# A change to a kernel

A Trainium2 kernel in raw Bass. Each change is traced through the code before it is run; then its result is given, and at the end why.

## The inputs

The reference program's inputs, by name, type and shape:

~~~text
x: float32 [8, 128, 512]
ctx_4096: float32 [8, 128, 512]
L0_ffn_weight: float32 [512, 512]
L0_ffn_bias: float32 [512]
L1_xattn_Wq: float32 [512, 4096]
L1_xattn_bq: float32 [4096]
L1_xattn_Wkv: float32 [512, 2048]
L1_xattn_bkv: float32 [2048]
L1_xattn_Wo: float32 [4096, 512]
L1_xattn_bo: float32 [512]
L1_ffn_W_base: float32 [512, 512]
L1_ffn_b_base: float32 [512]
L1_ffn_W_gate: float32 [8, 512]
L1_ffn_W_thr: float32 [512]
L1_ffn_b_thr: float32 [1]
L1_ffn_A_w: float32 [8, 16, 512]
L1_ffn_B_w: float32 [8, 512, 16]
L2_xattn_Wt: float32 [128, 128]
L2_xattn_Wp: float32 [128, 128]
L2_xattn_Wg: float32 [128, 128]
L2_xattn_Wz: float32 [128, 16]
L2_xattn_gn_w: float32 [128]
L2_xattn_gn_b: float32 [128]
L2_ffn_up: float32 [16, 32, 128]
L2_ffn_down: float32 [16, 128, 32]
L2_ffn_perm: int32 [512]
L3_xattn_Wq: float32 [4096, 512]
L3_xattn_Wk: float32 [1024, 512]
L3_xattn_Wv: float32 [1024, 512]
L3_xattn_Wd: float32 [512, 4096]
L3_ffn_w1: float32 [1376, 512]
L3_ffn_w2: float32 [1376, 512]
L3_ffn_w3: float32 [512, 1376]
~~~

## The kernel

This version passes the check below. Parts that the changes do not touch are left out, as marked.

~~~python
from contextlib import ExitStack
import numpy as np
import concourse.bass as bass
from concourse import mybir
ALU = mybir.AluOpType
ACT = mybir.ActivationFunctionType
AX = mybir.AxisListType
F32, F32R, I32 = mybir.dt.float32, mybir.dt.float32r, mybir.dt.int32
P = 128
D = 512
K_CH = D // P
N_BATCH = 8
HEAD_DIM = 128
# ... lines 14 to 19 stand in the diff
        self.sem, self.names, self.at = sem, list(names), 0
# ... lines 21 to 24 left out
    def value(self, name, k):
# ... lines 26 to 30 left out
def product(pe, out, lhs, rhs, first=True, last=True):
# ... lines 32 to 38 left out
    for _ in range(iterations):
# ... lines 40 to 45 left out
class Norm:
    def __init__(self, sb, name):
        self.stats = sb(name + "_stats", [P, 2, 6])
        self.mv = sb(name + "_mean_var", [P, 2, 2])
        self.var, self.rstd, self.tmp = (sb(name + x, [P, 2]) for x in ("_var", "_rstd", "_tmp"))
# ... lines 51 to 66 left out
def dft_matrices():
# ... lines 68 to 88 left out
    vob[L - 1] -= s.sum(0)
# ... lines 90 to 96 stand in the diff
        sem = lambda name: stack.enter_context(nc.semaphore("a_" + name))
# ... lines 98 to 102 left out
        ident = sb("ident", [P, P])
# ... lines 104 to 126 left out
        s_x, s_ctx, apart = sem("x"), sem("ctx"), sem("apart")
# ... lines 128 to 132 left out
        dve_s = Steps(sem("dve"), both("xn") + both("prod") + [(n, j) for j in (0, 1) for n in ("neg", "w")] + both("wT")
                      + [(n, j) for j in (0, 1) for n in ("we", "wo")] + both("x1") + both("xn2") + both("xT") + both("x2")
                      + both("xn3") + both("resid") + both("xnT"))
# ... lines 136 to 146 stand in the diff
                v = s.value((name, j), k) - len(s.names)
                if isinstance(v, int) and v <= 0:
# ... lines 149 to 154 stand in the diff
            with eng.Fori(1, PAIRS) as k:
                emit(k)
        @block.sync
        def _(sp):
            for dst, src in ((raw_dft, w["dft"]), (raw_w8, w["w8"]), (ident, w["ident"]), (bias8, w["bias8"].broadcast_to([P, D]))):
                sp.dma_start(dst[:], src).then_inc(s_const, 16)
            def emit(k):
                waits_before(sp, k, ("dve", "x1", 1))
# ... lines 163 to 169 stand in the diff
            pool.tensor_scalar(dft[:, 0], raw_dft[:], 1.0, 0.0, ALU.mult, ALU.add)
# ... lines 171 to 176 stand in the diff
                for j in (0, 1):
                    waits(pool, k, ("act", "xs", j))
                    pool_s.done(pool.tensor_tensor(xs[:, 1, j], xn[:, j], xs[:, 0, j], ALU.subtract), ("xs", j))
                for j in (0, 1):
                    waits(pool, k, ("dve", "prod", j))
# ... lines 182 to 187 stand in the diff
                        pool_s.done(pool.tensor_tensor(tsum[:, part], t1[:, part], t2[:, part], ALU.add), (n, j))
                        waits(pool, k, ("act", n, j))
                        pool_s.done(pool.tensor_tensor(prod[:, 1, part], tsum[:, part], prod[:, 0, part], ALU.subtract), (n + "low", j))
# ... lines 191 to 196 stand in the diff
            pe.wait_ge(s_const, 64)
            pe.wait_ge(s_bc, 1)
            pe.transpose(ps[0:1, 6, 0:P], wmax[:], ident[:]).then_inc(s_bc, 1)
# ... lines 200 to 260 left out
        def _(act):
            def emit(k):
# ... lines 263 to 297 left out
                for j in (0, 1):
                    waits(act, k, ("pe", "xnT", j), apart_for=True)
                    dst = xnT[:, 0, :, bass.ds(2 * P * k + j * P, P)]
# ... lines 301 to 303 left out
        def _(dve):
# ... lines 305 to 308 left out
            dve.tensor_reduce(wmax[:], raw_w8[:], AX.XY, ALU.max, apply_absolute_value=True).then_inc(s_bc, 1)
            dve.wait_ge(s_bc, 2)
            dve.tensor_reduce(wmax_all[0:1, :], ps[0:1, 6, 0:P], AX.X, ALU.max).then_inc(s_bc, 1)
# ... lines 312 to 317 left out
            dve.tensor_scalar(raw_w8[:], raw_w8[:], w8_inv[:], ROUND, ALU.mult, ALU.add)
            dve.drain()
# ... lines 320 to 326 stand in the diff
                    waits(dve, k, ("pe", "q", j), ("act", "vb", j))
                    dve.tensor_tensor(t1[:, j], ps[:, 4], spec[:, j, 0], ALU.mult)
                    dve_s.done(dve.tensor_tensor(t2[:, j], ps[:, 5], spec[:, j, 1], ALU.mult), ("prod", j))
                for j in (0, 1):
                    waits(dve, k, ("pe", "corr", j), apart_for=True)
# ... lines 332 to 381 left out
                for j in (0, 1):
                    dve_s.done(dve.tensor_copy(resid[:, bass.ds(2 * k + j, 1)].rearrange("p a d -> p (a d)"), x2[:, j]), ("resid", j))
                for j in (0, 1):
# ... lines 385 to 392 stand in the diff
    units = n_groups * N_BATCH
    scale = float(HEAD_DIM) ** -0.5
    HALF = 4
    with ExitStack() as stack:
        sb = lambda name, shape, dt=F32: stack.enter_context(nc.sbuf_tensor(tag + name, shape, dt))
        ps = lambda name, shape: stack.enter_context(nc.psum_tensor(tag + name, shape, F32))
        sem = lambda name: stack.enter_context(nc.semaphore(tag + name))
# ... lines 400 to 416 left out
        ident = sb("ident", [P, P])
# ... lines 418 to 438 left out
        s_apart = sem("apart")
        s_xb = sem("xb")
        pe_s, pe_t, pe_q, pe_kv, pe_o, pe_pv = (sem("pe_" + x) for x in ("s", "t", "q", "kv", "o", "pv"))
        act_t, act_e, act_q, act_kv, act_o = (sem("act_" + x) for x in ("t", "e", "q", "kv", "o"))
# ... lines 443 to 456 stand in the diff
            return k * N_BATCH + c if isinstance(k, int) else c
# ... lines 458 to 467 left out
        def kv_before(c, k):
            return k * 4 + 2 * (c // HALF + 1) + (0, 0, 1, 1)[c % HALF]
# ... lines 470 to 473 left out
        block = stack.enter_context(nc.Block())
        @block.sync
        def _(sp):
            for dst, src in ([(ident, w["ident"])]
                             + ([(bq, w["bq"]), (bk, w["bk"]), (bv, w["bv"]), (bo, w["bo"].broadcast_to([P, D]))] if biased else [])
# ... lines 479 to 485 stand in the diff
                        sp.wait_ge(s_wq, g * 4 + (j - 1))
# ... lines 487 to 494 left out
                for j in range(n_heads):
                    if started or j >= 2:
# ... lines 497 to 504 stand in the diff
            def pool_wait(s, value):
                pool.wait_ge(s, value)
                if not isinstance(value, int):
                    pool.sem_inc(s_apart, 1)
            def split(dst_hi, dst_lo, raw, done, static=True):
# ... lines 510 to 514 left out
                pool.tensor_tensor(dst_lo, raw, dst_hi, ALU.subtract).then_inc(done, 1)
            def q_split(j, n_raw):
                pool_wait(s_rawq[j % 2], n_raw * 32 + 16 * (j // 2 + 1))
                split(wq[:, 0, j], wq[:, 1, j], raw_q[:, j % 2], s_wq)
            def k_split(n_raw):
                pool_wait(s_rawk, n_raw * 16 + 16)
                split(wk[:, 0], wk[:, 1], raw_k[:], s_wk)
            def v_split(n_raw):
                pool_wait(s_rawv, n_raw * 16 + 16)
                split(wv[:, 0], wv[:, 1], raw_v[:], s_wv)
            def o_split(j, n_raw, parity):
# ... lines 526 to 530 left out
                split(hi, lo, raw_o[:, j % 2], s_wo, isinstance(parity, int))
            def rope_sum(n_before, read, n_read):
                pool.wait_ge(s_rot, n_before + 1)
                pool.wait_ge(read, n_read)
                pool.tensor_tensor(roped[:], rot_a[:], rot_b[:], ALU.add).then_inc(s_sum, 1)
            if biased:
                pool.wait_ge(s_const, 16 * n_const)
                for b in range(N_BATCH):
                    i = pool.tensor_tensor(resid[:, b], resid[:, b], bo[:], ALU.add)
                i.then_inc(s_xb, 1)
            for j in range(n_heads):
                q_split(j, 0)
            k_split(0)
            v_split(0)
            for j in range(n_heads):
                o_split(j, 0, 0)
            def emit(c, k):
                i = c % HALF
# ... lines 549 to 558 left out
                if next_weights_at(c, k):
# ... lines 560 to 562 left out
                    if i == 1:
                        pool.wait_ge(pe_kv, kv_before(c, k) + 1)
                        k_split(g_next)
                    if i == 3:
                        pool.wait_ge(pe_kv, kv_before(c, k) + 1)
                        v_split(g_next)
                        if unit(c, k) >= N_BATCH or not isinstance(k, int):
# ... lines 570 to 576 stand in the diff
                terms = [(a, b) for l, r in zip(lhs, rhs) for a, b in ((l[0], r[0]), (l[0], r[1]), (l[1], r[0]))]
# ... lines 578 to 582 left out
            def bank_read(c, k, job):
                i = c % HALF
                if (job, i) == ("q", 1):
                    if unit(c, k) > 0:
                        pe.wait_ge(dve_kv, kv_before(c, k))
# ... lines 588 to 591 left out
                elif (job, i) == ("q", 3):
                    pe.wait_ge(dve_kv, kv_before(c, k))
# ... lines 594 to 702 left out
        def _(dve):
# ... lines 704 to 707 left out
            def rotate(bank, n_done):
                src = ps_job[:, bank].rearrange("p (b t) -> p b t", b=HALF)
                both = lambda t, lo, hi: t[lo:hi].unsqueeze(1).broadcast_to([hi - lo, HALF, P])
                if not (isinstance(n_done, int) and n_done == 0):
                    dve.wait_ge(s_sum, n_done)
# ... lines 713 to 718 stand in the diff
                if valid(c, k, 0):
# ... lines 720 to 726 left out
                    else:
# ... lines 728 to 736 stand in the diff
                if valid(c, k, 0):
                    dve.wait_ge(act_e, count(c, k))
                    dve.reciprocal(recip[:, c % 2], sums[:, c % 2])
                    dve.drain()
                    dve.tensor_tensor(prob[:, c % 2], prob[:, c % 2], recip[:, c % 2].unsqueeze(2).broadcast_to([P, n_heads, P]),
                                      ALU.mult).then_inc(dve_n, 1)
                if jobs_at(c, k):
                    dve.wait_ge(act_q, job_count(c, k))
                    if rope:
                        low(qT[:, nhalf, 1, i], roped[:], qT[:, nhalf, 0, i]).then_inc(dve_q, 1)
# ... lines 747 to 749 left out
                    if i == 1:
                        if rope:
                            dve.wait_ge(pe_kv, kv_before(c, k) + 1)
                            rotate(0, rots + 1)
                            dve.wait_ge(act_kv, kv_before(c, k) + 1)
                            low(kT[:, nhalf, 1], roped[:], kT[:, nhalf, 0]).then_inc(dve_kv, 1)
                        else:
                            dve.wait_ge(act_kv, kv_before(c, k) + 1)
                            low(kT[:, nhalf, 1], ps_job[:, 0].rearrange("p (b t) -> p b t", b=HALF), kT[:, nhalf, 0], job_bias(c, k, "k")).then_inc(dve_kv, 1)
                    if i == 3:
                        dve.wait_ge(act_kv, kv_before(c, k) + 1)
                        low(vv[:, nhalf, 1], ps_job[:, 1].rearrange("p (b t) -> p b t", b=HALF), vv[:, nhalf, 0]).then_inc(dve_kv, 1)
                if valid(c, k, 2):
# ... lines 763 to 776 stand in the diff
    H2 = 16
    with ExitStack() as stack:
        sb = lambda name, shape, dt=F32: stack.enter_context(nc.sbuf_tensor("c_" + name, shape, dt))
        sem = lambda name: stack.enter_context(nc.semaphore("c_" + name))
# ... lines 781 to 787 left out
        group_ones, ident = sb("group_ones", [P, P]), sb("ident", [P, P])
# ... lines 789 to 792 left out
        s_const, s_setup, s_pick, s_set2, s_zero, s_x, s_ctx, apart = (sem(n) for n in ("const", "setup", "pick", "product", "zero", "x", "ctx", "apart"))
# ... lines 794 to 799 left out
        dve_s = Steps(sem("dve"), both("xn") + both("xT") + [("gneg", 0)] + both("hw") + both("hT") + both("x1") + both("xn2")
                      + both("p") + [("row", 0), ("affine", 0)] + both("x2") + both("xn3") + both("xT2") + both("xp")
# ... lines 802 to 812 stand in the diff
                v = s.value((name, j), k) - len(s.names)
                if isinstance(v, int) and v <= 0:
                    continue
                eng.wait_ge(s.sem, v)
            if apart_for and not isinstance(k, int):
                eng.sem_inc(apart, 1)
        with ExitStack() as once:
            tmp = lambda name, shape, dt=F32: once.enter_context(nc.sbuf_tensor("c_" + name, shape, dt))
            raw = tmp("raw", [P, 2, 2048])
# ... lines 822 to 833 left out
            def _(sp):
# ... lines 835 to 864 left out
            def _(pe):
                pe.wait_ge(s_const, 16 * n_const)
                pe.matmul(ps[:, 0, 0:P], wt_raw[:], wz_raw[:], start=True, stop=True).then_inc(s_set2, 1)
                pe.wait_ge(s_set2, 3)
                pe.wait_ge(s_pick, 1)
                pe.wait_ge(s_setup, len(staged))
            @setup.scalar
            def _(act):
                act.wait_ge(s_const, 16 * n_const)
                act.wait_ge(s_set2, 1)
                act.copy(wm[:, 0], ps[:, 0, 0:P]).then_inc(s_set2, 1)
            @setup.vector
            def _(dve):
                dve.wait_ge(s_const, 16 * n_const)
                dve.tensor_scalar(thr_b[:], thr_b[:], -1.0, None, ALU.mult)
                dve.tensor_copy(perm_row[:], perm_row_i[:])
                dve.tensor_copy(perm_col[:], perm_col_i[:])
                dve.drain()
                for c in range(K_CH):
                    dve.tensor_scalar(pick[:, c], perm_row[:], iota_col[:, c:c + 1], None, ALU.is_equal)
                    i = dve.tensor_scalar(pickT[:, c], iota_row[:], perm_col[:, c:c + 1], None, ALU.is_equal)
                i.then_inc(s_pick, 1)
                dve.wait_ge(s_set2, 2)
                dve.tensor_tensor(wm[:, 1], ps[:, 0, 0:P], wm[:, 0], ALU.subtract).then_inc(s_set2, 1)
# ... lines 889 to 908 left out
# ... lines 909 to 914 stand in the diff
            with eng.Fori(1, PAIRS) as k:
                emit(k)
        @block.sync
        def _(sp):
# ... lines 919 to 928 stand in the diff
                for j in (0, 1):
                    waits(pool, k, ("act", "xs", j))
                    pool_s.done(pool.tensor_tensor(xs[:, 1, j], xn[:, j], xs[:, 0, j], ALU.subtract), ("xs", j))
# ... lines 932 to 937 stand in the diff
                        pool_s.done(pool.tensor_tensor(acts[:, 1, 4 * r:4 * r + 4], act_f[:, r % 2], acts[:, 0, 4 * r:4 * r + 4], ALU.subtract), (f"up{r}", j))
            loop(pool, emit)
        @block.tensor
        def _(pe):
            def emit(k):
                chunk = lambda c: slice(c * P, (c + 1) * P)
                def turn(step, bank, src, before=()):
                    for j in (0, 1):
                        waits(pe, k, ("dve", step[1], j))
                        waits_before(pe, k, *before)
                        for c in range(4):
                            i = pe.transpose(ps[:, bank + j, chunk(c)], src[:, j, chunk(c)], ident[:])
                        pe_s.done(i, (step[0], j))
# ... lines 951 to 998 left out
        def _(act):
            def emit(k):
# ... lines 1001 to 1042 left out
                for j in (0, 1):
                    waits(act, k, ("pe", "xnT", j), apart_for=True)
                    act_s.done(act.copy(xnT[:, 0, :, bass.ds(2 * P * k + j * P, P)], four(ps[:, j])), ("xnT", j))
# ... lines 1046 to 1052 stand in the diff
                    for j in (0, 1):
                        waits(dve, k, ("act", step, j), **kw)
# ... lines 1055 to 1157 left out
                norm.emit(dve, [x[:, j] for j in (0, 1)], xn_of, lambda i, j: dve_s.done(i, ("xn4", j)))
# ... lines 1159 to 1252 stand in the diff
    NH = (HID + P - 1) // P
    HALF = 4
    rows = [min(P, HID - P * c) for c in range(NH)]
    with ExitStack() as stack:
        sb = lambda name, shape, dt=F32: stack.enter_context(nc.sbuf_tensor("e_" + name, shape, dt))
        sem = lambda name: stack.enter_context(nc.semaphore("e_" + name))
        w1 = sb("w1", [P, 2, K_CH, HID], F32R)
        w2 = sb("w2", [P, 2, K_CH, HID], F32R)
        w3 = sb("w3", [P, 2, NH, D], F32R)
        ps = stack.enter_context(nc.psum_tensor("e_ps", [P, 8, 512], F32))
        ident = sb("ident", [P, P])
        s_in, s_id, s_t, s_hi, s_lo = [sem(f"in{i}") for i in range(3)], sem("id"), sem("t"), sem("hi"), sem("lo")
        jobs = [(m, c) for m in (0, 1) for c in range(NH)] + [(2, c) for c in range(NH)]
        with ExitStack() as once:
# ... lines 1267 to 1269 left out
            def _(sp):
                sp.dma_start(ident[:], ident_dram).then_inc(s_id, 16)
                for n, (m, c) in enumerate(jobs):
# ... lines 1273 to 1275 left out
                    if m < 2:
                        src = (w1d, w2d)[m][c * P:c * P + r, :]
                        sp.dma_start(nat[0:r, n % 3], src).then_inc(s_in[n % 3], 16)
                    else:
                        src = w3d.rearrange("(q p) h -> p q h", p=P)[:, :, c * P:c * P + r]
                        sp.dma_start(nat[:, n % 3].rearrange("p (q h) -> p q h", q=4)[:, :, 0:r], src).then_inc(s_in[n % 3], 16)
            @block.tensor
            def _(pe):
# ... lines 1284 to 1301 left out
            def _(act):
                for n, (m, c) in enumerate(jobs):
                    act.wait_ge(s_t, n + 1)
                    dst, src = views(n, m, c, 0)
                    act.copy(dst, src).then_inc(s_hi, 1)
            @block.vector
            def _(dve):
                for n, (m, c) in enumerate(jobs):
                    dve.wait_ge(s_hi, n + 1)
                    lo, src = views(n, m, c, 1)
                    dve.tensor_tensor(lo, src, views(n, m, c, 0)[0], ALU.subtract).then_inc(s_lo, 1)
# ... lines 1313 to 1316 left out
        pe_h, pe_o, act_g, act_h, dve_h, dve_l, dve_x, s_out = (sem(n) for n in ("pe_h", "pe_o", "act_g", "act_h", "dve_h", "dve_l", "dve_x", "out"))
        block = stack.enter_context(nc.Block())
        @block.sync
        def _(sp):
            with sp.Fori(0, 2) as k:
                for b in range(HALF):
                    sp.wait_ge(dve_x, k * HALF + (b + 2))
                    sp.dma_start(out[bass.ds(HALF * k + b, 1)].rearrange("a p d -> (a p) d"), res[:, b]).then_inc(s_out, 16)
            sp.wait_ge(s_out, 1 + 16 * 2 * HALF)
# ... lines 1326 to 1350 left out
        def _(act):
            with act.Fori(0, 2) as k:
                for c in range(NH + 1):
                    if c < NH:
                        r = rows[c]
                        act.wait_ge(pe_h, k * NH + (c + 1))
                        act.activation(silu_g[0:r, c % 2], ps[0:r, 2 * (c % 2)], ACT.Silu).then_inc(act_g, 1)
                        act.wait_ge(dve_h, k * NH + (c + 1))
                        act.copy(hs[0:r, c % 2, 0], hid[0:r, c % 2]).then_inc(act_h, 1)
# ... lines 1360 to 1376 left out
def load_context(nc, tag, ctxT, src):
    with ExitStack() as stack:
        raw = stack.enter_context(nc.sbuf_tensor(tag + "raw", [P, K_CH, 1024], F32))
        s_in = [stack.enter_context(nc.semaphore(tag + f"in{c}")) for c in range(K_CH)]
        s_hi = stack.enter_context(nc.semaphore(tag + "hi"))
        block = stack.enter_context(nc.Block())
        @block.sync
        def _(sp):
            for c in range(K_CH):
                sp.dma_start(raw[:, c], src[:, c]).then_inc(s_in[c], 16)
        @block.scalar
        def _(act):
            for c in range(K_CH):
                act.wait_ge(s_in[c], 16)
                act.copy(ctxT[:, 0, c], raw[:, c]).then_inc(s_hi, 1)
        @block.vector
        def _(dve):
            for c in range(K_CH):
                dve.wait_ge(s_hi, c + 1)
                dve.tensor_tensor(ctxT[:, 1, c], raw[:, c], ctxT[:, 0, c], ALU.subtract)
def norm_and_turn(nc, tag, resid, xnT, ident_dram):
    with ExitStack() as stack:
        sb = lambda name, shape, dt=F32: stack.enter_context(nc.sbuf_tensor(tag + name, shape, dt))
        sem = lambda name: stack.enter_context(nc.semaphore(tag + name))
        ident, xn = sb("ident", [P, P]), sb("xn", [P, 4, D])
        norm = Norm(sb, "norm")
        ps = stack.enter_context(nc.psum_tensor(tag + "ps", [P, 4, 512], F32))
        s_id, s_xn, s_t, s_hi, s_lo = (sem(n) for n in ("id", "xn", "t", "hi", "lo"))
        block = stack.enter_context(nc.Block())
        four = lambda t: t.rearrange("p (c t) -> p c t", c=K_CH)
        @block.sync
        def _(sp):
            sp.dma_start(ident[:], ident_dram).then_inc(s_id, 16)
        @block.tensor
        def _(pe):
            pe.wait_ge(s_id, 16)
            for b in range(N_BATCH):
                pe.wait_ge(s_xn, b + 1)
                if b >= 4:
                    pe.wait_ge(s_lo, b - 3)
                for c in range(K_CH):
                    i = pe.transpose(ps[:, b % 4, c * P:(c + 1) * P], xn[:, b % 4, c * P:(c + 1) * P], ident[:])
                i.then_inc(s_t, 1)
        @block.scalar
        def _(act):
            for b in range(N_BATCH):
                act.wait_ge(s_t, b + 1)
                act.copy(xnT[:, 0, :, b * P:(b + 1) * P], four(ps[:, b % 4])).then_inc(s_hi, 1)
        @block.vector
        def _(dve):
            for b in range(0, N_BATCH + 2, 2):
                if b < N_BATCH:
                    if b >= 4:
                        dve.wait_ge(s_t, b - 2)
                    norm.emit(dve, [resid[:, b + j] for j in (0, 1)], [xn[:, (b + j) % 4] for j in (0, 1)], lambda i, j: i.then_inc(s_xn, 1))
                    dve.drain()
                if b >= 2:
                    for j in (b - 2, b - 1):
                        dve.wait_ge(s_hi, j + 1)
# ... lines 1436 to 1457 stand in the diff
    I = {name: np.asarray(a) for name, a in inputs.items()}
# ... lines 1459 to 1478 left out
    arrays = {
# ... lines 1480 to 1494 left out
        "down": I["L2_ffn_down"].reshape(4, 4, P, 32).transpose(2, 0, 1, 3),
# ... lines 1496 to 1502 stand in the diff
    for name, a in arrays.items():
# ... lines 1504 to 1508 left out
    four_layers(nc, {
        "ident": d["ident"], "ctxT": d["ctxT"], "layer0": d, "layer12": d,
# ... lines 1511 to 1517 stand in the diff
~~~

## The check

Each version is built for the chip and then run in the instruction-level simulator with its race detector on. The run must end, and the outputs must be finite and agree with the reference within bounds. A version can fail by a data race, a semaphore race, a deadlock, NaN or inf, wrong values, a read of memory that it has not written, or a refusal by the build. The simulator fills memory that was never written with NaN and refuses most reads of bytes that still belong to an earlier tile. The race detector takes semaphore waits and drains, with what follows from them, as order. Queue order serves between TensorE's matmuls and transposes, except in the row-tile case below; on another engine it does not order a compute instruction's write after an earlier compute instruction's read, whatever the distance. It also counts as data races, when nothing orders them, two engines on one PSUM bank and 32-partition quadrant, reads included; two matmuls from different row tiles of one tiling mode into one bank and quadrant; and two Pool instructions in which different Q7 cores both read or both write the same 16 partitions, the cores being counted from each operand's start partition. A wait on an engine's compute instruction covers its earlier compute instructions. Most reads of SBUF or PSUM bytes last written under another tensor's name are refused, padding included.

## Change 1, to the kernel above

~~~diff
--- before.py
+++ after.py
@@ -14,6 +14,7 @@
 N_KV = 8
 GROUP = 4
 HIDDEN = 1376
+CODE_TILES = 35
 EPS = 1e-5
 class Steps:
     def __init__(self, sem, names):
@@ -90,7 +91,108 @@
     iodd = np.where(imag, s, c).T * (2.0 / (2 * L))
     mats = [qa, qb, va, vb, voa, vob, woa, wob, icorr, ieven, iodd]
     return np.ascontiguousarray(np.stack(mats, 1).astype(np.float32))
-def correlation_and_quantized_ffn(nc, resid, xnT, w):
+NF4_CODE = [-1.0, -0.6961928009986877, -0.5250730514526367, -0.39491748809814453, -0.28444138169288635,
+            -0.18477343022823334, -0.09105003625154495, 0.0, 0.07958029955625534, 0.16093020141124725,
+            0.24611230194568634, 0.33791524171829224, 0.44070982933044434, 0.5626170039176941, 0.7229568362236023, 1.0]
+class CodeTiles:
+    BLOCK = 64
+    def __init__(self, nc, stack, name, codes, worker, first, per_pass, passes):
+        self.src, self.dst = codes
+        self.on_pool = worker == "pool"
+        self.first, self.per_pass, self.total = first, per_pass, per_pass * passes
+        sb = lambda n, shape: stack.enter_context(nc.sbuf_tensor(name + n, shape, F32))
+        sem = lambda n: stack.enter_context(nc.semaphore(name + n))
+        nb = D // self.BLOCK
+        self.v, self.u = sb("v", [P, nb, self.BLOCK]), sb("u", [P, nb, self.BLOCK])
+        if self.on_pool:
+            self.step = sb("step", [P, nb, self.BLOCK])
+        self.absmax, self.inv, self.zero = sb("absmax", [P, nb]), sb("inv", [P, nb]), sb("zero", [P, nb])
+        self.s_in, self.s_scaled, self.s_coded, self.s_out, self.apart = (sem(n) for n in ("in", "scaled", "coded", "out", "apart"))
+        code = np.array(NF4_CODE, np.float32)
+        self.bounds = [float(b) for b in (code[:-1] + code[1:]) * np.float32(0.5)]
+        self.rises = [float(r) for r in code[1:] - code[:-1]]
+        self.queues = {}
+    def _wide(self, t):
+        return t[:].unsqueeze(2).broadcast_to([P, D // self.BLOCK, self.BLOCK])
+    def _rows(self, t, n):
+        rows = t[bass.ds((n + self.first) * P, P)] if not isinstance(n, int) else t[(n + self.first) * P:(n + self.first + 1) * P]
+        return rows.rearrange("p (n b) -> p n b", b=self.BLOCK)
+    def _load(self, sp, n):
+        sp.dma_start(self.v[:], self._rows(self.src, n)).then_inc(self.s_in, 16)
+    def start(self, sp):
+        sp.sem_inc(self.s_out, 1)
+        self._load(sp, 0)
+    def turn(self, sp, k, i):
+        n = k * self.per_pass + i
+        sp.wait_ge(self.s_coded, n + 1)
+        sp.dma_start(self._rows(self.dst, n), self.u[:]).then_inc(self.s_out, 16)
+        self._load(sp, n + 1)
+    def finish(self, sp):
+        sp.wait_ge(self.s_out, 16 * self.total + 1)
+        sp.wait_ge(self.s_in, 16 * (self.total + 1))
+    def _wait(self, eng, s, value):
+        eng.wait_ge(s, value)
+        if not isinstance(value, int):
+            eng.sem_inc(self.apart, 1)
+    def _scale(self, dve, n):
+        def part_1():
+            self._wait(dve, self.s_in, 16 * (n + 1))
+            dve.tensor_reduce(self.absmax[:], self.v[:], AX.X, ALU.max, apply_absolute_value=True)
+            dve.drain()
+            dve.tensor_scalar(self.zero[:], self.absmax[:], 0.0, None, ALU.is_equal)
+            dve.drain()
+            dve.tensor_tensor(self.inv[:], self.absmax[:], self.zero[:], ALU.add)
+            dve.drain()
+            dve.reciprocal(self.inv[:], self.inv[:])
+            dve.drain()
+        def part_2():
+            dve.tensor_tensor(self.v[:], self.v[:], self._wide(self.inv), ALU.mult).then_inc(self.s_scaled, 1)
+        return [part_1, part_2]
+    def _code(self, eng, n):
+        def first():
+            self._wait(eng, self.s_scaled, n + 1)
+            self._wait(eng, self.s_out, 16 * n + 1)
+            eng.tensor_scalar(self.u[:], self.v[:], self.bounds[14], self.rises[14], ALU.is_gt, ALU.mult)
+            eng.drain()
+        def rise(r):
+            eng.tensor_scalar(self.u[:], self.u[:], r, None, ALU.add)
+            eng.drain()
+        def bracket(b):
+            eng.scalar_tensor_tensor(self.u[:], self.v[:], b, self.u[:], ALU.is_gt, ALU.mult)
+            eng.drain()
+        def step(b, r):
+            eng.tensor_scalar(self.step[:], self.v[:], b, r, ALU.is_gt, ALU.mult)
+            eng.drain()
+        def add():
+            eng.tensor_tensor(self.u[:], self.u[:], self.step[:], ALU.add)
+            eng.drain()
+        def minus_one():
+            eng.tensor_scalar(self.u[:], self.u[:], 1.0, -1.0, ALU.mult, ALU.add)
+            eng.drain()
+        def unscale():
+            eng.tensor_tensor(self.u[:], self.u[:], self._wide(self.absmax), ALU.mult).then_inc(self.s_coded, 1)
+        def last():
+            eng.scalar_tensor_tensor(self.u[:], self.u[:], -1.0, self._wide(self.absmax), ALU.add, ALU.mult).then_inc(self.s_coded, 1)
+        ops = [first]
+        if self.on_pool:
+            for r, b in zip(self.rises[13::-1], self.bounds[13::-1]):
+                ops += [lambda r=r, b=b: step(b, r), add]
+            return ops + [minus_one, unscale]
+        for r, b in zip(self.rises[13::-1], self.bounds[13::-1]):
+            ops += [lambda r=r: rise(r), lambda b=b: bracket(b)]
+        return ops + [last]
+    def begin(self, eng, k, scale=False, code=False):
+        ops = []
+        for i in range(self.per_pass):
+            n = k * self.per_pass + i
+            ops += (self._scale(eng, n) if scale else []) + (self._code(eng, n) if code else [])
+        self.queues[id(eng)] = ops
+    def fill(self, eng, steps=10 ** 6):
+        ops = self.queues.get(id(eng), [])
+        while ops and steps:
+            ops.pop(0)()
+            steps -= 1
+def correlation_and_quantized_ffn(nc, resid, xnT, w, codes, tiles):
     NAMES = ["qa", "qb", "va", "vb", "voa", "vob", "woa", "wob", "icorr", "ieven", "iodd"]
     with ExitStack() as stack:
         sb = lambda name, shape, dt=F32: stack.enter_context(nc.sbuf_tensor("a_" + name, shape, dt))
@@ -136,11 +238,12 @@
         pool_s = Steps(sem("pool"), both("cs") + both("xs") + [(n, j) for j in (0, 1) for n in ("psum", "plow")]
                        + [(n, j) for j in (0, 1) for n in ("we", "welow", "wo", "wolow")] + both("x1b"))
         steps = {"pe": pe_s, "act": act_s, "dve": dve_s, "pool": pool_s}
-        def waits(eng, k, *names, apart_for=False):
+        def wait_for(eng, k, *names, apart_for=False):
             for who, name, j in names:
                 eng.wait_ge(steps[who].sem, steps[who].value((name, j), k))
             if apart_for and not isinstance(k, int):
                 eng.sem_inc(apart, 1)
+        waits = wait_for
         def waits_before(eng, k, *names):
             for who, name, j in names:
                 s = steps[who]
@@ -149,6 +252,7 @@
                     continue
                 eng.wait_ge(s.sem, v)
         PAIRS = N_BATCH // 2
+        streams = {who: CodeTiles(nc, stack, "a_n_" + who, codes, who, *tile, PAIRS) for who, tile in tiles.items()}
         block = stack.enter_context(nc.Block())
         def loop(eng, emit):
             emit(0)
@@ -163,7 +267,13 @@
                 sp.dma_start(x_in[:], w["x"][bass.ds(2 * k, 2)].rearrange("b p d -> p b d")).then_inc(s_x, 16)
                 waits_before(sp, k, ("act", "cs", 1), ("pool", "cs", 1))
                 sp.dma_start(ctx_in[:], w["ctx"][bass.ds(2 * k, 2)].rearrange("b p d -> p b d")).then_inc(s_ctx, 16)
+                for st in streams.values():
+                    st.turn(sp, k, 0)
+            for st in streams.values():
+                st.start(sp)
             loop(sp, emit)
+            for st in streams.values():
+                st.finish(sp)
         @block.gpsimd
         def _(pool):
             pool.wait_ge(s_const, 64)
@@ -171,6 +281,8 @@
             pool.drain()
             pool.tensor_tensor(dft[:, 1], raw_dft[:], dft[:, 0], ALU.subtract).then_inc(s_setup, 1)
             def emit(k):
+                for who, st in streams.items():
+                    st.begin(pool, k, code=who == "pool")
                 for j in (0, 1):
                     waits(pool, k, ("act", "cs", j))
                     pool_s.done(pool.tensor_tensor(cs[:, 1, j], ctx_in[:, j], cs[:, 0, j], ALU.subtract), ("cs", j))
@@ -182,6 +294,8 @@
                     pool_s.done(pool.tensor_tensor(tsum[:, j], t1[:, j], t2[:, j], ALU.add), ("psum", j))
                     waits(pool, k, ("act", "prod", j))
                     pool_s.done(pool.tensor_tensor(prod[:, 1, j], tsum[:, j], prod[:, 0, j], ALU.subtract), ("plow", j))
+                if "pool" in streams:
+                    streams["pool"].fill(pool, 16)
                 for j in (0, 1):
                     for n, part in (("we", 0), ("wo", 1)):
                         waits(pool, k, ("dve", n, j))
@@ -191,6 +305,8 @@
                 for j in (0, 1):
                     waits(pool, k, ("dve", "x1", j))
                     pool_s.done(pool.tensor_tensor(x1b[:, j], x1[:, j], bias8[:], ALU.add), ("x1b", j))
+                if "pool" in streams:
+                    streams["pool"].fill(pool)
             loop(pool, emit)
         @block.tensor
         def _(pe):
@@ -320,7 +436,13 @@
             dve.tensor_scalar(raw_w8[:], raw_w8[:], ROUND, 127.0, ALU.subtract, ALU.min)
             dve.drain()
             dve.tensor_scalar(w8[:], raw_w8[:], -127.0, None, ALU.max).then_inc(s_bc, 1)
+            def waits(eng, k, *names, apart_for=False):
+                for st in streams.values():
+                    st.fill(dve, 2)
+                wait_for(eng, k, *names, apart_for=apart_for)
             def emit(k):
+                for who, st in streams.items():
+                    st.begin(dve, k, scale=True, code=who == "dve")
                 dve.wait_ge(s_x, k * 16 + 16)
                 norm.emit(dve, [x_in[:, j] for j in (0, 1)], [xn[:, j] for j in (0, 1)], lambda i, j: dve_s.done(i, ("xn", j)))
                 for j in (0, 1):
@@ -385,8 +507,10 @@
                     waits(dve, k, ("act", "xnT", j), apart_for=True)
                     sl = bass.ds(2 * P * k + j * P, P)
                     dve_s.done(dve.tensor_tensor(xnT[:, 1, :, sl], ps[:, 4 + j].rearrange("p (c t) -> p c t", c=K_CH), xnT[:, 0, :, sl], ALU.subtract), ("xnT", j))
+                for st in streams.values():
+                    st.fill(dve)
             loop(dve, emit)
-def grouped_attention(nc, tag, resid, xnT, ctxT, w, tables):
+def grouped_attention(nc, tag, resid, xnT, ctxT, w, tables, codes=None, tiles=None):
     rope = tables is not None
     biased = w.get("bq") is not None
     n_groups, n_heads = w["wq"].shape[0], w["wq"].shape[1]
@@ -443,14 +567,19 @@
         dve_m, dve_t, dve_n, dve_q, dve_kv, dve_x, dve_o = (
             sem("dve_" + x) for x in ("m", "t", "n", "q", "kv", "x", "o"))
         s_rot, s_sum = sem("rot"), sem("sum")
-        def kv_before(c, k):
-            return k * 4 + 2 * (c // HALF + 1) + (0, 0, 1, 1)[c % HALF]
-        def schedule(eng, emit):
+        tiles = tiles or {}
+        streams = {who: CodeTiles(nc, stack, tag + "n_" + who, codes, who, *tile, n_groups - 2) for who, tile in tiles.items()}
+        def schedule(eng, emit, begin=None):
             for n in range(-HALF, HALF):
                 emit(n, 0)
             with eng.Fori(0, n_groups - 2) as k:
+                if begin:
+                    begin(k)
                 for c in range(HALF, HALF + N_BATCH):
                     emit(c, k)
+                for st in streams.values():
+                    if id(eng) in st.queues:
+                        st.fill(eng)
             for c in range(HALF, units + 2 - N_BATCH * (n_groups - 2)):
                 emit(c, n_groups - 2)
         def unit(c, k):
@@ -479,7 +608,7 @@
                              + ([(cosT, tables[0]), (sinT, tables[1]), (mask, tables[2])] if rope else [])):
                 sp.dma_start(dst[:], src).then_inc(s_const, 16)
             def loads(g):
-                started = not isinstance(g, int)
+                started = not isinstance(g, int) or g > 0
                 group = lambda name: w[name][bass.ds(g, 1)]
                 for j in range(n_heads):
                     if started or j >= 2:
@@ -497,8 +626,17 @@
                         sp.wait_ge(s_wo, g * 4 + (j - 1))
                     sp.dma_start(raw_o[:, j % 2], group("wo")[:, j].rearrange("a d n -> (a d) n")).then_inc(s_rawo[j % 2], 16)
             loads(0)
-            with sp.Fori(1, n_groups) as g:
+            for st in streams.values():
+                st.start(sp)
+            loads(1)
+            loads(2)
+            with sp.Fori(3, n_groups) as g:
                 loads(g)
+                for st in streams.values():
+                    st.turn(sp, g - 3, 0)
+            for st in streams.values():
+                st.turn(sp, n_groups - 3, 0)
+                st.finish(sp)
             sp.wait_ge(s_const, 16 * n_const)
         @block.gpsimd
         def _(pool):
@@ -570,7 +708,9 @@
                             pool.wait_ge(pe_o, count(c, k, 4))
                         for j in range(n_heads):
                             o_split(j, g_next, g_next % 2)
-            schedule(pool, emit)
+                if "pool" in streams:
+                    streams["pool"].fill(pool, 6 if (c // HALF) % 2 else 2)
+            schedule(pool, emit, lambda k: [st.begin(pool, k, code=who == "pool") for who, st in streams.items()])
         @block.tensor
         def _(pe):
             def product(out, lhs, rhs):
@@ -713,6 +853,9 @@
                 dve.tensor_tensor(rot_a[:], src, both(cosT, 0, P), ALU.mult)
                 dve.tensor_tensor(rot_b[64:128], src[0:64], both(sinT, 0, 64), ALU.mult)
                 dve.tensor_tensor(rot_b[0:64], src[64:128], both(sinT, 64, P), ALU.mult).then_inc(s_rot, 1)
+            def background(steps=1):
+                for st in streams.values():
+                    st.fill(dve, steps)
             def emit(c, k):
                 i, nhalf = c % HALF, (c // HALF + 1) % 2
                 rots = rots_before(c, k)
@@ -728,9 +871,11 @@
                         dve.tensor_reduce(negmax[:, c % 2], ps_s[:, c % 2], AX.X, ALU.max, negate=True)
                     dve.drain()
                     dve.tensor_scalar(negmax[:, c % 2], negmax[:, c % 2], scale, None, ALU.mult).then_inc(dve_m, 1)
+                background()
                 if valid(c, k, 1):
                     dve.wait_ge(act_t, count(c, k, 1))
                     low(probT[:, 1], ps_t[:], probT[:, 0]).then_inc(dve_t, 1)
+                background()
                 if jobs_at(c, k) and rope:
                     dve.wait_ge(pe_q, job_count(c, k))
                     rotate(BANK_Q[i], rots)
@@ -763,14 +908,16 @@
                     dve.wait_ge(pe_o, count(c, k, 2))
                     x_b = resid[:, (c - 2) % 8]
                     dve.tensor_tensor(x_b, ps_o[:, c % 2], x_b, ALU.add).then_inc(dve_x, 1)
+                background()
                 if valid(c, k, 1):
                     dve.wait_ge(act_o, count(c, k, 1))
                     low(oT[:, 1], ps_v[:], oT[:, 0], v_bias(c, k)).then_inc(dve_o, 1)
+                background(2)
             if biased:
                 dve.wait_ge(s_xb, 1)
             dve.wait_ge(s_const, 16 * n_const)
-            schedule(dve, emit)
-def expert_group_and_permuted_ffn(nc, resid, xnT, w):
+            schedule(dve, emit, lambda k: [st.begin(dve, k, scale=True, code=who == "dve") for who, st in streams.items()])
+def expert_group_and_permuted_ffn(nc, resid, xnT, w, codes, tiles):
     E, R = 8, 16
     GATES = E + 1
     NL = E * R + GATES + 1
@@ -802,11 +949,12 @@
                       + [(n, j) for j in (0, 1) for n in ("up0", "up1", "up2", "up3", "yT")] + both("x3") + both("xn4") + both("resid") + both("xnT"))
         pool_s = Steps(sem("pool"), both("cs") + both("xs") + both("x1c") + [(n, j) for j in (0, 1) for n in ("up0", "up1", "up2", "up3")])
         steps = {"pe": pe_s, "act": act_s, "dve": dve_s, "pool": pool_s}
-        def waits(eng, k, *names, apart_for=False):
+        def wait_for(eng, k, *names, apart_for=False):
             for who, name, j in names:
                 eng.wait_ge(steps[who].sem, steps[who].value((name, j), k))
             if apart_for and not isinstance(k, int):
                 eng.sem_inc(apart, 1)
+        waits = wait_for
         def waits_before(eng, k, *names, apart_for=False):
             for who, name, j in names:
                 s = steps[who]
@@ -909,6 +1057,7 @@
         yT = sb("yT", [P, 2, 2, 4, P], F32R)
         norm = Norm(sb, "norm")
         PAIRS = N_BATCH // 2
+        streams = {who: CodeTiles(nc, stack, "c_n_" + who, codes, who, *tile, PAIRS) for who, tile in tiles.items()}
         block = stack.enter_context(nc.Block())
         def loop(eng, emit):
             emit(0)
@@ -919,10 +1068,22 @@
             def emit(k):
                 waits_before(sp, k, ("act", "cs", 1), ("pool", "x1c", 1))
                 sp.dma_start(ctx_in[:], w["ctx"][bass.ds(2 * k, 2)].rearrange("b p d -> p b d")).then_inc(s_ctx, 16)
+                for share in range(1, 7):
+                    for st in streams.values():
+                        for i in range(st.per_pass):
+                            if -(-6 * (i + 1) // st.per_pass) == share:
+                                st.turn(sp, k, i)
+            for st in streams.values():
+                st.start(sp)
             loop(sp, emit)
+            for st in streams.values():
+                st.finish(sp)
         @block.gpsimd
         def _(pool):
             def emit(k):
+                for who, st in streams.items():
+                    st.begin(pool, k, code=who == "pool")
+                streams["pool"].fill(pool, 16)
                 for j in (0, 1):
                     waits(pool, k, ("act", "cs", j))
                     pool_s.done(pool.tensor_tensor(cs[:, 1, j], ctx_in[:, j], cs[:, 0, j], ALU.subtract), ("cs", j))
@@ -932,6 +1093,7 @@
                 for j in (0, 1):
                     waits(pool, k, ("dve", "xn2", j))
                     pool_s.done(pool.tensor_tensor(x[:, j], x[:, j], ctx_in[:, j], ALU.add), ("x1c", j))
+                streams["pool"].fill(pool)
                 for j in (0, 1):
                     for r in range(4):
                         waits(pool, k, ("dve", f"up{r}", j))
@@ -1046,7 +1208,13 @@
             loop(act, emit)
         @block.vector
         def _(dve):
+            def waits(eng, k, *names, apart_for=False):
+                for st in streams.values():
+                    st.fill(dve, 2)
+                wait_for(eng, k, *names, apart_for=apart_for)
             def emit(k):
+                for who, st in streams.items():
+                    st.begin(dve, k, scale=True, code=who == "dve")
                 four = lambda t: t.rearrange("p (c t) -> p c t", c=4)
                 xn_of = [xn[:, j] for j in (0, 1)]
                 def turned(step, dst, bank, **kw):
@@ -1159,94 +1327,9 @@
                 for j in (0, 1):
                     dve_s.done(dve.tensor_copy(resid[:, bass.ds(2 * k + j, 1)].rearrange("p a d -> p (a d)"), x[:, j]), ("resid", j))
                 turned("xnT", lambda a, j: xnT[:, a, :, bass.ds(2 * P * k + j * P, P)], 0, apart_for=True)
+                for st in streams.values():
+                    st.fill(dve)
             loop(dve, emit)
-NF4_CODE = [-1.0, -0.6961928009986877, -0.5250730514526367, -0.39491748809814453, -0.28444138169288635,
-            -0.18477343022823334, -0.09105003625154495, 0.0, 0.07958029955625534, 0.16093020141124725,
-            0.24611230194568634, 0.33791524171829224, 0.44070982933044434, 0.5626170039176941, 0.7229568362236023, 1.0]
-def nf4_round_trip(nc, flats, scratch):
-    BLOCK = 64
-    F = flats[0].shape[1]
-    TILE = F // 2
-    NB = TILE // BLOCK
-    code = np.array(NF4_CODE, np.float32)
-    bounds = [float(b) for b in (code[:-1] + code[1:]) * np.float32(0.5)]
-    rises = [float(r) for r in code[1:] - code[:-1]]
-    ON_POOL = range(1, 15, 2)
-    MB = 4
-    with ExitStack() as stack:
-        sb = lambda name, shape, dt=F32: stack.enter_context(nc.sbuf_tensor("n_" + name, shape, dt))
-        sem = lambda name: stack.enter_context(nc.semaphore("n_" + name))
-        raw, out = sb("raw", [P, 2, TILE]), sb("out", [P, TILE])
-        step = sb("step", [P, MB, TILE])
-        sum_v, sum_p = sb("sum_v", [P, TILE]), sb("sum_p", [P, TILE])
-        absmax, inv, zero = sb("absmax", [P, NB]), sb("inv", [P, NB]), sb("zero", [P, NB])
-        s_in, s_v, s_p, s_free, s_out, s_done = [sem("in0"), sem("in1")], sem("v"), sem("p"), sem("free"), sem("out"), sem("done")
-        blocks = lambda t: t.rearrange("p (n b) -> p n b", b=BLOCK)
-        wide = lambda t: t.unsqueeze(2).broadcast_to([P, NB, BLOCK])
-        block = stack.enter_context(nc.Block())
-        n_m = len(flats)
-        @block.sync
-        def _(sp):
-            for m in range(n_m):
-                for h in (0, 1):
-                    if m:
-                        sp.wait_ge(s_done, 2 * (m - 1) + h + 1)
-                    sp.dma_start(raw[:, h], flats[m][:, h * TILE:(h + 1) * TILE]).then_inc(s_in[h], 16)
-                for h in (0, 1):
-                    t = 2 * m + h
-                    sp.wait_ge(s_done, t + 1)
-                    sp.dma_start(scratch[m][:, h * TILE:(h + 1) * TILE], out[:]).then_inc(s_out, 16)
-            sp.wait_ge(s_out, 16 * 2 * n_m)
-        @block.gpsimd
-        def _(pool):
-            n_adds = len(ON_POOL) - 1
-            for t in range(2 * n_m):
-                if t:
-                    pool.wait_ge(s_done, t)
-                for a, i in enumerate(ON_POOL):
-                    if a == 0:
-                        continue
-                    pool.wait_ge(s_v, 7 * t + a + 1)
-                    first = step[:, ON_POOL[0] % MB] if a == 1 else sum_p[:]
-                    pool.tensor_tensor(sum_p[:], first, step[:, i % MB], ALU.add).then_inc(s_p, 1)
-                    pool.drain()
-        @block.vector
-        def _(dve):
-            for t in range(2 * n_m):
-                h = t % 2
-                dve.wait_ge(s_in[h], 16 * (t // 2 + 1))
-                v = raw[:, h]
-                dve.tensor_reduce(absmax[:], blocks(v), AX.X, ALU.max, apply_absolute_value=True)
-                dve.drain()
-                dve.tensor_scalar(zero[:], absmax[:], 0.0, None, ALU.is_equal)
-                dve.drain()
-                dve.tensor_tensor(inv[:], absmax[:], zero[:], ALU.add)
-                dve.drain()
-                dve.reciprocal(inv[:], inv[:])
-                dve.drain()
-                dve.tensor_tensor(blocks(v), blocks(v), wide(inv[:]), ALU.mult)
-                dve.drain()
-                for i in range(15):
-                    on_pool = i in ON_POOL
-                    if on_pool:
-                        a = list(ON_POOL).index(i)
-                        if a >= 2:
-                            dve.wait_ge(s_p, 6 * t + a - 1)
-                        dve.tensor_scalar(step[:, i % MB], v, bounds[i], rises[i], ALU.is_gt, ALU.mult).then_inc(s_v, 1)
-                    elif i == 0:
-                        dve.tensor_scalar(sum_v[:], v, bounds[i], rises[i], ALU.is_gt, ALU.mult)
-                    else:
-                        dve.tensor_scalar(step[:, i % MB], v, bounds[i], rises[i], ALU.is_gt, ALU.mult)
-                        dve.drain()
-                        dve.tensor_tensor(sum_v[:], sum_v[:], step[:, i % MB], ALU.add)
-                        dve.drain()
-                dve.wait_ge(s_p, 6 * (t + 1))
-                dve.scalar_tensor_tensor(sum_v[:], sum_v[:], -1.0, sum_p[:], ALU.add, ALU.add)
-                dve.drain()
-                if t:
-                    dve.wait_ge(s_out, 16 * t)
-                dve.tensor_tensor(blocks(out[:]), blocks(sum_v[:]), wide(absmax[:]), ALU.mult).then_inc(s_done, 1)
-                dve.drain()
 def swiglu(nc, resid, xnT, scratch, ident_dram, out):
     w1d, w2d, w3d = scratch
     HID = w1d.shape[0]
@@ -1436,22 +1519,22 @@
                         sl = slice(j * P, (j + 1) * P)
                         dve.tensor_tensor(xnT[:, 1, :, sl], four(ps[:, j % 4]), xnT[:, 0, :, sl], ALU.subtract).then_inc(s_lo, 1)
 def four_layers(nc, w, out):
-    scratch = [nc.dram_tensor(f"dequantized_w{i + 1}", s, F32, kind="Internal").ap() for i, s in enumerate(((HIDDEN, D), (HIDDEN, D), (D, HIDDEN)))]
-    flat = lambda t: t.rearrange("a b -> (a b)").rearrange("(p f) -> p f", p=P)
+    scratch = nc.dram_tensor("dequantized", w["quantized"].shape, F32, kind="Internal").ap()
+    codes = (w["quantized"], scratch)
     with ExitStack() as stack:
         resid = stack.enter_context(nc.sbuf_tensor("resid", [P, N_BATCH, D], F32))
         xnT = stack.enter_context(nc.sbuf_tensor("xnT", [P, 2, K_CH, N_BATCH * P], F32R))
-        nf4_round_trip(nc, [flat(w["ffn3"][n]) for n in ("w1", "w2", "w3")], [flat(t) for t in scratch])
-        correlation_and_quantized_ffn(nc, resid, xnT, w["layer0"])
+        correlation_and_quantized_ffn(nc, resid, xnT, w["layer0"], codes, {"pool": (0, 1)})
         with nc.sbuf_tensor("ctxT", [P, 2, K_CH, N_BATCH * P], F32R) as ctxT:
             load_context(nc, "l1_", ctxT, w["ctxT"])
-            grouped_attention(nc, "g1_", resid, xnT, ctxT, w["gqa1"], None)
-        expert_group_and_permuted_ffn(nc, resid, xnT, w["layer12"])
+            grouped_attention(nc, "g1_", resid, xnT, ctxT, w["gqa1"], None, codes, {"dve": (4, 1), "pool": (10, 1)})
+        expert_group_and_permuted_ffn(nc, resid, xnT, w["layer12"], codes, {"dve": (16, 2), "pool": (24, 1)})
         with nc.sbuf_tensor("ctxT_again", [P, 2, K_CH, N_BATCH * P], F32R) as ctxT:
             load_context(nc, "l3_", ctxT, w["ctxT"])
-            grouped_attention(nc, "g3_", resid, xnT, ctxT, w["gqa3"], w["tables3"])
+            grouped_attention(nc, "g3_", resid, xnT, ctxT, w["gqa3"], w["tables3"], codes, {"dve": (28, 1)})
         norm_and_turn(nc, "t_", resid, xnT, w["ident"])
-        swiglu(nc, resid, xnT, scratch, w["ident"], out)
+        w3 = scratch[2 * HIDDEN:3 * HIDDEN].rearrange("a b -> (a b)").rearrange("(d h) -> d h", d=D)
+        swiglu(nc, resid, xnT, (scratch[0:HIDDEN], scratch[HIDDEN:2 * HIDDEN], w3), w["ident"], out)
 def kernel(**inputs):
     import concourse.bacc as _bacc
     from concourse.bass_utils import run_bass_kernel_spmd as _run
@@ -1496,7 +1579,8 @@
         "perm": perm[None], "perm_col": perm.reshape(K_CH, P).T,
         "wq3": q_in(I["L3_xattn_Wq"].T), "wk3": kv_in(I["L3_xattn_Wk"].T), "wv3": kv_in(I["L3_xattn_Wv"].T),
         "wo3": I["L3_xattn_Wd"].T.reshape(N_KV, GROUP, P, D),
-        "w1": I["L3_ffn_w1"], "w2": I["L3_ffn_w2"], "w3": I["L3_ffn_w3"],
+        "quantized": np.concatenate([I["L3_ffn_w1"], I["L3_ffn_w2"], I["L3_ffn_w3"].reshape(HIDDEN, D),
+                                     np.zeros((CODE_TILES * P - 3 * HIDDEN, D), np.float32)], 0),
     }
     nc = _bacc.Bacc("TRN2", target_bir_lowering=False, num_devices=1, dynamic_dma_scratch_size=1024)
     feeds, d = {}, {}
@@ -1511,7 +1595,7 @@
         "gqa1": pick("wq1", "wk1", "wv1", "wo1", "bq1", "bk1", "bv1", "bo1", "ident"),
         "gqa3": pick("wq3", "wk3", "wv3", "wo3", "ident"),
         "tables3": (d["cosT"], d["sinT"], d["mask"]),
-        "ffn3": {n: d[n] for n in ("w1", "w2", "w3")},
+        "quantized": d["quantized"],
     }, out)
     r = _run(nc, [feeds], core_ids=[0])
     return r.results[0]["out_0_dram"]
~~~

### Trace

1. The hunks, in order.
   - `CODE_TILES = 35` sets the DRAM row padding.
   - `CodeTiles` is new: buffers `v`, `u`, `step`, `absmax`, `inv`, `zero`; semaphores `s_in`, `s_scaled`, `s_coded`, `s_out`, `apart`.
   - First layer: `waits` is renamed `wait_for`, one pool stream is added, SP gets `turn`/`start`/`finish`, Pool and DVE get `begin`/`fill`, and DVE `waits` also fills 2 steps.
   - `grouped_attention`: streams, `schedule(..., begin)`, SP weight loads peeled to groups 0, 1, 2 with turns in the loop from 3, fills on Pool and DVE.
   - Expert layer: the same pattern as the first layer, with dve and pool streams.
   - `nf4_round_trip` is removed.
   - `four_layers`: one `scratch` of quantized shape, tiles shared out. The host concatenates the weights.

2. Tile coverage. The first layer takes 0..3. g1, with 8 groups (`reshape(N_KV, GROUP, P, D)`), has 6 passes: dve 4..9, pool 10..15. The expert layer takes dve 16..23 and pool 24..27. g3 takes dve 28..33. Needed rows are 3*1376 = 4128, that is 32.25 tiles, so tiles 0..32 hold data. The furthest prefetch is tile 34, inside 35 tiles. Coverage holds.

3. Are the shared buffers of one stream ordered? `v` is loaded, scaled by DVE (`s_scaled`), read by the coding engine, then `s_coded` fires; `turn` waits `s_coded >= n + 1` before it stores `u` and loads `v` again. `absmax` is rewritten only after `s_in >= 16*(n+2)`, whose load follows `s_coded`. `u` is rewritten after `s_out >= 16*n + 1`, where the 1 comes from `sp.sem_inc(self.s_out, 1)`. The chain closes both ways. An all-zero padding block gives zero = 1 and inv = 1, hence no division by zero.

4. Are operands legal? Pool uses `tensor_scalar` and `tensor_tensor` on SBUF only; the `scalar_tensor_tensor` form stays on DVE. All operands start at partition 0, so quadrants agree and each Q7 core keeps to its own partitions. Successive steps on `u` are parted by drains. The space total cannot be formed from the printed lines.

5. First layer, progress. SP: `start` loads tile 0, then emit(0) issues x and ctx, then `turn(0)` waits `s_coded >= 1`. DVE emit(0) reaches part_1 in its first `waits`, `s_in` = 16 arrives, part_2 raises `s_scaled`. Pool codes tile 0 in `fill(pool, 16)` and the final `fill`. Nothing in pair 0 needs more from SP. The next trip: x load 1 follows `turn(0)`, and tile 1 was loaded by that turn. Pair 1 issues x and ctx before `turn(1)`. No cycle here, and the last trip is drained by `finish`.

6. Attention, the split counts. `s_wq` rises by one per `q_split`, four per group. Group 0 is split before the schedule. K weights are split at `i == 1` after `pe_kv >= kv_before(c, k) + 1`; a group has two halves of four units, so the next weights can only replace the current ones in a group's second half, c = 0..3 in the prologue and c = 8..11 in a pass. The condition line `next_weights_at` is left out, but the `pe_o` wait with `count(c, k, 4)` and the parity `g_next % 2` fit this: prologue splits group 1, pass k splits group k+2. Six passes give groups 2..7, matching `n_groups - 2`.

7. What does SP need to complete `loads(g)`? The printed wait is `sp.wait_ge(s_wq, g * 4 + (j - 1))`, over two raw slots (`raw_q[:, j % 2]`). For g = 3: j = 0 needs 11, j = 1 needs 12, j = 2 needs 13. Groups 0..2 give 12 splits in all, so 13 is the first split of group 3 itself. By step 6 that falls in pass 1 at c = 8. In the unchanged code this was only a wait for a slot, with nothing behind it that pass 1 needed early.

8. What now sits behind it? `loads(1)`, `loads(2)`, then the loop: `loads(g)` followed by `st.turn(sp, g - 3, 0)`. So `turn(0)` is issued only after `loads(3)` has passed its j = 2 wait. `turn(0)` is what loads tile 1, since `start` loads only tile 0.
   - Pass 0: tile 0 is present (`s_in` = 16). DVE and Pool code it; c = 8..11 splits group 2; `loads(2)` finishes. No block.
   - Pass 1: `begin(k)` with n = 1. At c = 4 the first `background()` on DVE runs part_1, whose wait is `s_in >= 16 * 2 = 32`. Only `turn(0)` can supply this.

9. Can the split of group 3 come anyway? DVE stands still at c = 4 of pass 1. Pool at c = 4 runs `fill(pool, 6 ...)`, whose `first` waits `s_scaled >= 2`, raised by DVE part_2 of tile 1. So Pool stops before c = 8 too. `s_wq` stays at 12, SP stays in `loads(3)` at j = 2, `turn(0)` never issues, and `s_in` stays at 16. Pool → DVE → SP → Pool is a closed cycle on every schedule. In g3, with only the dve stream, Pool lacks the coding wait, but its c = 8 split follows PE work that needs DVE results.

10. Remaining places, briefly. In the expert layer SP issues `ctx` before the turns; a second dve tile waits for the turn of the first, with the shares ordered dve first, then pool on the sixth share. DVE's dve stream is coded without Pool, and Pool's code follows DVE's scale, so no cycle shows. The scratch reads in `swiglu` come after `finish` has waited the stores. The w3 view is rows 2752..4127, flattened to 512 by 1376, as the host laid it out.

11. Weighing. Values, tile coverage and the handoffs within one stream hold. The certain fault is the placing of `turn(g - 3)` behind `loads(g)`: in pass 1 of the first grouped attention DVE waits for tile 1, whose load stands behind a weight load that needs Pool's later split. A left-out support is `next_weights_at`, fixed closely by the counts. The forecast is that the run stops there with engines waiting on each other.

Verdict before the run: it deadlocks (chance of passing: 6 in 100).

### Result

The version deadlocked.

~~~text
DeadlockException: Deadlock detected!
simulate(): machine quiescent with 35 timeline(s) still parked — deadlock:
  core 0 I-12337: parked on SemWait { wait: SyncWait { sync_type: semaphore, id: 127, ant_name: Some("g1_wq"), wait_mode: sem_ge_reg, wait_value: None, wait_reg: Some("SP_tmp_1680") }, receive_overhead_ns: 0 }
  core 0 I-1864: parked on SemWait { wait: SyncWait { sync_type: semaphore, id: 159, ant_name: Some("g1_n_poolscaled"), wait_mode: sem_ge_reg, wait_value: None, wait_reg: Some("Pool_tmp_1861") }, receive_overhead_ns: 8 }
  core 0 I-2544: parked on SemWait { wait: SyncWait { sync_type: semaphore, id: 145, ant_name: Some("g1_dve_t"), wait_mode: sem_ge_reg, wait_value: None, wait_reg: Some("PE_tmp_2449") }, receive_overhead_ns: 29 }
~~~

## Trying a fix

Steps 7 to 9 hold. The stuck wait on `g1_wq` is the wait in `loads(3)` at j = 2 for 13; `g1_n_poolscaled` is Pool's wait for 2 in `first`. The line on `g1_dve_t` is PE's and follows from the halted DVE. `turn(g - 3)` must precede `loads(g)`, in g3 likewise.

~~~diff
--- before.py
+++ after.py
@@ -632,7 +632,7 @@
             loads(2)
             with sp.Fori(3, n_groups) as g:
-                loads(g)
                 for st in streams.values():
                     st.turn(sp, g - 3, 0)
+                loads(g)
             for st in streams.values():
                 st.turn(sp, n_groups - 3, 0)
~~~

`turn(g - 3)` waits only for coding that pass g - 3 finishes by its last `fill`, and that pass splits group g - 1, loaded earlier. Tile g - 2 then arrives before pass g - 2 needs it, and `loads(g)` meets its splits in that pass. Turn 5 still follows `loads(7)`. Counts and space stay the same. The risk is a race or stop in the expert layer or g3, which the first run never reached; the handoffs as recounted show none. Chance of passing: 85 in 100.

The patched version passed the check.

The pass confirms that putting `turn(g - 3)` before `loads(g)` opens the cycle; the patched version was not run on a chip. It cures the fault and keeps both streams. It gives up an overlap: the first weight loads of a later group now also wait for the coding of tile g - 3. That group 3 is split in pass 1 rests on the left-out `next_weights_at`. The loop also serves g3, and no other printed place needs mending. The new order does not make tile g - 2 arrive before pass g - 2 asks for it; it makes the issue of that load independent of pass g - 2, and DVE still waits on `s_in`.

## Why change 1 failed

The deciding rule is that an engine's queue cannot pass an unmet wait, so whatever stands behind it waits too. The old kernel had the same slot wait on the weight splits, but no tile loads stood behind it, so nothing that Pool needed to reach the awaited split was held back. A chip would hang too: the debugging page of the Trainium skill lists an unsatisfiable set of semaphore waits as a hang.

The trace in hindsight. The forecast was right, for the right cause. Steps 7 to 9 decided it. Step 6 rested on left-out lines, since the body of `next_weights_at` is not printed; placing group 3's split in pass 1 was an inference from the counts. SP parked on a register-valued `g1_wq` wait, and the pass once the turn stood ahead of `loads(g)`, bear it out. Step 9's aside on g3 was not reached in the failing version. The doubts of steps 4 and 10 about space, operands and the expert layer raise no failure in the patched version.

To carry over. When prefetches for a new stream are queued behind existing loads on one in-order queue, compute which consumer step each earlier wait needs, and check that this step does not need the load standing behind it, directly or through another engine.
